# A change to a kernel

A Trainium2 kernel in raw Bass. Each change is traced through the code before it is run; then its result is given, and at the end why.

## The inputs

From the reference program:

~~~python
kernel_name = 'mk_adaln_ffn_d1_seqx_r2_ff45a4'
~~~

The reference program's inputs, by name, type and shape:

~~~text
x: float32 [32, 128, 2048]
cond_128: float32 [32, 128]
fside_S_0: float32 [128]
L0_cond_weight: float32 [128, 32, 9]
L0_cond_c_weight: float32 [128, 128]
L0_ffn_gate: float32 [8, 16]
L0_ffn_kernel: float32 [2048, 2048]
L0_ffn_bias: float32 [2048]
L0_ffn_lora_A: float32 [16, 32, 2048]
L0_ffn_lora_B: float32 [16, 2048, 32]
L0_ffn_lora_A_shared: float32 [32, 2048]
L0_ffn_lora_B_shared: float32 [2048, 32]
~~~

## The kernel

This version passes the check below. Parts that the changes do not touch are left out, as marked.

~~~python
from contextlib import ExitStack
import concourse.bass as bass
from concourse import mybir
F32 = mybir.dt.float32
F32R = mybir.dt.float32r
ALU = mybir.AluOpType
AX_X = mybir.AxisListType.X
P = 128
NS, CH, L = 32, 128, 2048
GR, TAPS = 4, 9
GC = CH // GR
S4 = 4
WIN = 16
HALF = L // 2
# ... lines 15 to 20 left out
NP = NS // 2
# ... lines 22 to 24 left out
QS = NP // 2
# ... lines 26 to 39 left out
ADD_E1, ADD_U2, ADD_L11, ADD_P5, ADD_P5B, ADD_U3_21, ADD_L21, ADD_U3B, ADD_L22, ADD_L12 = range(1, 11)
ADDS = (("E1", 0, 0, None), ("U2", 0, 1, None), (EV_L11, 0, 0, ADD_E1), (EV_P5, 0, 1, ADD_U2), (EV_P5, 1, 1, None),
        ("U3", 1, 0, None), (EV_L21, 1, 0, ADD_U3_21), ("U3", 1, 1, ADD_P5B), (EV_L22, 1, 1, ADD_U3B),
        (EV_L12, 0, 1, ADD_P5))
NADD = len(ADDS)
LAST_ADD = ((ADD_L11, 0, 0), (ADD_L21, 1, 0), (ADD_L22, 1, 1), (ADD_L12, 0, 1))
# ... lines 46 to 53 left out
def build(nc, x, cond, conv_bias, conv_w, c_weight, gate, W, ffn_bias, lora_A, lora_B, lora_As, lora_Bs, out):
# ... lines 55 to 65 left out
    T4_d, T5_d, T6_d, T7_d = (dram(n, (NCH, P, HALF)) for n in ("T4", "T5", "T6", "T7"))
    V4_d, V5_d, V6_d, V7_d = (dram(n, (NCH // 2, P, 512)) for n in ("V4", "V5", "V6", "V7"))
    Z4_d, Z5_d, Z6_d, Z7_d = (dram(n, (NCH // 2, P, 512)) for n in ("Z4", "Z5", "Z6", "Z7"))
    A11_d, A12_d, A22_d = (dram(n, (NP, P, HALF)) for n in ("A11", "A12", "A22"))
    A21_d, S1_d = (dram(n, (NP, P, HALF)) for n in ("A21", "S1"))
    E1_d, U2_d, U3_d, U4_d = (dram(n, (NP, P, HALF)) for n in ("E1", "U2", "U3", "U4"))
    with ExitStack() as ctx:
        def sb(name, shape, dt=F32):
            return ctx.enter_context(nc.sbuf_tensor(name, shape, dt))
        def sem(name):
            return ctx.enter_context(nc.semaphore(name))
        w_hi = sb("w_hi", [P, SLOTS, HALF], F32R)
        w_lo = sb("w_lo", [P, SLOTS, HALF], F32R)
        y_t = sb("y_t", [P, 2, NCH, 2, P], F32R)
        st = sb("st", [P, 4, HALF])
        g = sb("g", [P, 8, HALF])
# ... lines 82 to 86 left out
        b_raw = sb("b_raw", [P, HALF])
        b_hi = sb("b_hi", [P, HALF], F32R)
        b_two = sb("b_two", [P, HALF], F32R)
# ... lines 90 to 105 left out
        W_v = W.rearrange("(w t) (c m) -> c t w m", t=WIN, m=HALF)
# ... lines 107 to 117 left out
        other = [x_raw[:, b * HALF:(b + 1) * HALF] for b in range(2)]
# ... lines 119 to 131 left out
        conv_place = [(xh_flat[:, k * HALF:(k + 1) * HALF], xl_flat[:, k * HALF:(k + 1) * HALF]) for k in range(2)] + [
            (cw_flat[:, 0:HALF], cw_flat[:, HALF:2 * HALF])]
# ... lines 134 to 136 left out
        y_part = [cw_flat[:, 2 * HALF:3 * HALF].rearrange("p (c h o) -> p c h o", h=2, o=P)] + [
# ... lines 138 to 146 left out
        part_src = [{"a11": y[0][:, 0:512], "a12": y[0][:, 512:HALF], "a21": y[1][:, 0:512], "a22": y[1][:, 512:HALF],
                     "S1": s_one, "S3": s_one, "S2": s_two, "S4": s_two} for y in pass_y]
        def second(t, v4, v5, v6, v7):
            return [t[0:4][:, :, 0:512], t[4:8][:, :, 0:512], v4, v6, v5, v7, t[4:8][:, :, 512:HALF]]
# ... lines 151 to 153 left out
        pass_out = [[g[:, 6], g[:, 0]], [g[:, 7], g[:, 1]]]
        bias_rows = [x_raw[:, 0:HALF], g[:, 5]]
# ... lines 156 to 248 left out
        x_lo_ready = sem("x_lo_ready")
        cb_in = [sem("cb_in0"), sem("cb_in1")]
        conv_done = sem("conv_done")
        y_evac = sem("y_evac")
        y_added = sem("y_added")
        yc_out = [sem("yc_out0"), sem("yc_out1")]
        a1_in = [sem("a1_in0"), sem("a1_in1")]
        s1_ready = sem("s1_ready")
        s2_ready = sem("s2_ready")
        other_in = [sem("other_in0"), sem("other_in1")]
        diff_ready = sem("diff_ready")
        s_out = [sem("s_out0"), sem("s_out1")]
        y_in = [sem("y_in0"), sem("y_in1")]
        y_hi_ready = sem("y_hi_ready")
        y_lo_ready = sem("y_lo_ready")
        a_in = sem("a_in")
        as_hi_ready = sem("as_hi_ready")
        a_hi_ready = sem("a_hi_ready")
        a_lo_ready = sem("a_lo_ready")
        ax_done = sem("ax_done")
        ax_upper = sem("ax_upper")
        ax_both = sem("ax_both")
        ax_sum = sem("ax_sum")
        ax_ready = sem("ax_ready")
        ax_hi_ready = sem("ax_hi_ready")
        ax_lo_ready = sem("ax_lo_ready")
        part_out = sem("part_out")
        axp_in = sem("axp_in")
        axs_out = [sem("axs_out0"), sem("axs_out1")]
        ax1_out = sem("ax1_out")
        axj_in = [sem("axj_in0"), sem("axj_in1")]
        axd_ready = sem("axd_ready")
        axd_hi_ready = sem("axd_hi_ready")
        axd_lo_ready = sem("axd_lo_ready")
        axd_out = sem("axd_out")
        axs_in = [sem("axs_in0"), sem("axs_in1")]
        b_in = sem("b_in")
        bsh_in = sem("bsh_in")
        b_hi_ready = sem("b_hi_ready")
        b_lo_ready = sem("b_lo_ready")
        sums_ready = sem("sums_ready")
        pass_ev = sem("pass_ev")
        pass_res = [sem("pass_res0"), sem("pass_res1")]
        pass_copied = sem("pass_copied")
        pass_u = sem("pass_u")
        pass_added = sem("pass_added")
        main_done = sem("main_done")
        lora_done = sem("lora_done")
        evac_act = sem("evac_act")
        evac_dve = sem("evac_dve")
        evac_u = sem("evac_u")
        stage_in = [sem("stage_in0"), sem("stage_in1")]
        stage_out = [sem("stage_out0"), sem("stage_out1")]
        xres_in = [sem("xres_in0"), sem("xres_in1")]
        pre_added = sem("pre_added")
        u2_in = [sem("u2_in0"), sem("u2_in1")]
        u4_out = [sem("u4_out0"), sem("u4_out1")]
        def x_split_wait(eng, v):
            if v == 0:
                eng.wait_ge(x0_lo, GR)
            else:
                eng.wait_ge(x_lo_ready, 2 * v)
        def back(u):
            return u if u < 4 * NP else u - NP
        def evac_no(u):
            return back(u) - NP
        def phase_of(r):
            return 4 if r < QS else 6
        def first_pair(r):
            return phase_of(r) * NP + 2 * (r % QS)
        def y_no(u):
            return u if u < 4 * NP else u + 3 * NP
        def part_no(r, e):
            return 4 * NP + 8 * r + e if r < QS else 9 * NP + 7 * (r - QS) + e
        def part_nos(r, what):
            return part_no(r, PARTS[phase_of(r)].index(what))
        def w_no(f, c):
            return {4: 4 * NCH, 5: 4 * NCH + 14, 6: 5 * NCH + 14}.get(f, NCH * f) + c
        def t_no(f, c):
            return {4: 4 * NCH, 5: 4 * NCH + 12, 6: 5 * NCH + 12}.get(f, NCH * f) + c
        def t_free(f, c):
            n = t_no(f, c)
            return n - 3 if n < 4 * NCH + 16 else n - 1
        def w_slot(f, c):
            return last_slot[c] if f == 5 else (NCH * f + c) % SLOTS
        def pair_stage(F, n):
            return st[:, t_no(F, n) % 4] if n < 12 else xres[n % 2]
        def xres_no(u):
            return u % NP // 2 + (NP // 2 + 2 if u // NP == 5 else 1)
        def has_conv(u):
            return u < NU and u // NP in (0, 2)
        def conv_index(u):
            return u % NP + (NP if u // NP == 2 else 0)
        def outer_apart(v):
            return v not in (0, 1, NP, NP + 1)
        def added_index(v):
            return v - 2 if v < NP else v - 4
        def conv_sample(v):
            return 2 * (v % NP) + v // NP
        def y_index(u):
            return u - NP if u // NP == 1 else u - 2 * NP
        def next_x(u):
            if u in (2 * NP - 3, 2 * NP - 2):
                return NP if u == 2 * NP - 3 else None
            return conv_index(u + 2) if has_conv(u + 2) else None
        def lora_index(u):
# ... lines 355 to 368 left out
            return 0 <= u < NU and u // NP in (0, 2, 3)
        block = ctx.enter_context(nc.Block())
        @block.sync
        def _(sp):
            def load_x(v):
                if v == 1:
                    sp.wait_ge(q0_act, GR)
                    sp.wait_ge(q0_dve, GR)
                else:
                    sp.wait_ge(xq_act, v - 1)
                    sp.wait_ge(xq_dve, v - 1)
                if v == NP:
                    sp.wait_ge(bias_ready, 1)
                sp.dma_start(x_raw[:], x[conv_sample(v)]).then_inc(x_in, 16)
            def load_ctx(v):
                if v >= 2:
                    sp.wait_ge(y_evac, 4 * (v - 1))
                n = conv_sample(v)
                sp.dma_start(ctx_bias[:, v % 2, :], ctx_d[n:n + 1, :].to_broadcast([P, CH])).then_inc(cb_in[v % 2], 16)
            def load_lora_A(k):
                if k == 1:
                    sp.wait_ge(as_done, 1)
                elif k >= 2:
                    sp.wait_ge(w_lo_ready, 2 + 2 * k)
                sp.dma_start(la_raw[k], lora_A[:, k * R8:(k + 1) * R8, :]).then_inc(la_in[k], 16)
            def load_lora_B(q):
                sp.dma_start(lora_B_raw.rearrange("p (n r) -> p n r", r=RANK),
                             lora_B.rearrange("n (q p) r -> q p n r", p=P)[q]).then_inc(lb_raw_in, 16)
            def load_t(f, c):
                n = t_no(f, c)
                if n >= 4:
                    sp.wait_ge(w_lo_ready, t_free(f, c))
                if f == 2 and c == 0:
                    sp.wait_ge(form_out, 64 * NCH)
                sp.dma_start(st[:, n % 4], T_SRC[f][c]).then_inc(t_in[n % 4], 16)
            def load_pair(F, n):
                i, j = divmod(n, 2)
                if n < 12:
                    sp.wait_ge(w_lo_ready, t_free(F, n))
                elif F == 4:
                    sp.wait_ge(s_out[0], 16 * NP)
                    sp.wait_ge(pre_added, NP)
                else:
                    sp.wait_ge(pre_added, 2 * NP + n - 13)
                sp.wait_ge(form_out, 64 * (NCH + (4 if F == 4 else 8)))
                sp.dma_start(pair_stage(F, n).rearrange("p (c m) -> p c m", m=512),
                             PAIR_SRC[F][i][2 * j:2 * j + 2].rearrange("c p m -> p c m")
                             ).then_inc(t_in[t_no(F, n) % 4] if n < 12 else xres_in[n % 2], 16)
            def load_pass_out(r, j):
                F, q = phase_of(r), r % QS
                p = 2 * q + j
                stores = 16 * 2 * NP if F == 4 else 16 * 7 * NP // 2
                if q >= 2:
                    sp.wait_ge(stage_out[j], stores + 32 * (q - 1))
                elif j == 0:
                    sp.wait_ge(stage_out[q], stores)
                elif F == 4:
                    sp.wait_ge(s1_ready, NP)
                    sp.wait_ge(yc_out[0], 16 * NV)
                    sp.wait_ge(yc_out[1], 16 * NV)
                    sp.wait_ge(stage_out[1], stores - 16 + 16 * q)
                else:
                    sp.wait_ge(u4_out[q], 16 * (NP // 2))
                if F == 6:
                    sp.wait_ge(u4_out[p % 2], 16 * (p // 2 + 1))
                sp.dma_start(pass_out[q % 2][j], (U3_d if F == 4 else U4_d)[p]).then_inc(stage_in[j], 16)
            def load_pass_y(r, j):
                q, u = r % QS, first_pair(r) + j
                if r == 1:
                    sp.wait_ge(diff_ready, NP)
                else:
                    sp.wait_ge(y_lo_ready, part_no(r - 1, 0))
                    sp.wait_ge(sums_ready, 4 * (r - 1))
                sp.wait_ge(y_in[j], 16 * (y_index(u) // 2))
                sp.dma_start(pass_y[q % 2][j], (A22_d if r < QS else A12_d)[u % NP]).then_inc(y_in[j], 16)
            def load_pass_ax(r, j):
                q, u = r - QS, first_pair(r)
                if q == 0:
                    sp.wait_ge(lora_done, 2 * NP - 1 + j)
                elif q == 1:
                    sp.wait_ge(ax_done, 4 * NP)
                else:
                    sp.wait_ge(pass_ev, EVS * (r - 2) + (EV_L12, EV_L22)[j])
                sp.wait_ge(axd_out, 16 * NP)
                sp.wait_ge(axs_in[j], 16 * ((u - 5 * NP) // 2))
                sp.dma_start(pass_ax[q % 2][j].bitcast(F32), axs_d[2 * q + j]).then_inc(axs_in[j], 16)
            def load_two_ax(q, j):
                p = 2 * q + j
                if q >= 1:
                    sp.wait_ge(ax_ready, 3 * NP + p - 1)
                    sp.wait_ge(axd_lo_ready, p - 1)
                elif j == 0:
                    sp.wait_ge(ax_ready, 3 * NP)
                else:
                    sp.wait_ge(y_evac, 4 * NV)
                sp.wait_ge(part_out, 16 * (NP + p + 1))
                sp.wait_ge(ax1_out, 16 * NP)
                sp.dma_start(axp_two[j], part_2[p]).then_inc(axj_in[j], 16)
                sp.dma_start(axd_two[j], ax_first[p]).then_inc(axj_in[j], 16)
            def store_two_ax(q, j):
                p = 2 * q + j
                sp.wait_ge(ax_lo_ready, NP + p + 1)
                sp.dma_start(axs_2[p], ax_words[:, j]).then_inc(axs_out[j], 16)
            def store_two_axd(q, j):
                p = 2 * q + j
                sp.wait_ge(axd_lo_ready, p + 1)
                sp.dma_start(axs_d[p], axd_words).then_inc(axd_out, 16)
            def store_pass(r, n):
                F, q = phase_of(r), r % QS
                add, j, h = LAST_ADD[n]
                sp.wait_ge(pass_added, NADD * r + add)
                c0 = h * 512 + (0 if F == 4 else HALF)
                sp.dma_start(out[2 * (2 * q + j) + (1 if F == 4 else 0)][:, c0:c0 + 512],
                             pass_out[q % 2][j][:, h * 512:(h + 1) * 512]).then_inc(stage_out[j], 16)
            def load_a(u):
                f, b = u // NP, u % NP // 2
                if ax_index(u) >= 1:
                    sp.wait_ge(a_lo_ready, ax_index(u) // 2)
                if f in (0, 1) and b == 0:
                    sp.wait_ge(amix_out[f], 16 * 2)
                sp.dma_start(a_raw[:], mixed_A[1 if f in (1, 4) else 0][:, b].rearrange("p k n -> p (k n)")
                             ).then_inc(a_in, 16)
            def load_y(u):
                f, p, b = u // NP, u % NP, u % 2
                if f == 1:
                    sp.wait_ge(yc_out[1], 16 * (p + 1))
                    if p < 2:
                        sp.wait_ge(form_out, 64 * NCH)
                elif f == 3 and p < 2:
                    sp.wait_ge(s2_ready, NP - 1 + p)
                elif f == 4:
                    sp.wait_ge(yc_out[1], 16 * (NP + p + 1))
                elif f == 5:
                    sp.wait_ge(s_out[0], 16 * (p + 1))
                elif f == 6:
                    sp.wait_ge(s_out[1], 16 * NP)
                if f == 5 and p < 2:
                    sp.wait_ge(y_lo_ready, part_no(QS - 1, 0))
                    sp.wait_ge(sums_ready, 4 * (QS - 1))
                elif u - 2 >= NP and (f != 3 or p >= 2):
                    sp.wait_ge(y_lo_ready, y_no(u - 2) + 1)
                src = {1: A12_d, 3: A11_d, 4: A22_d, 5: S1_d, 6: A12_d}[f]
                sp.dma_start(y_in_buf[b], src[p]).then_inc(y_in[b], 16)
            def load_other(u):
                p, b = u % NP, u % 2
                sp.wait_ge(yc_out[0], 16 * (NP + p + 1))
                if p < 2:
                    sp.wait_ge(xq_act, NV - 1)
                    sp.wait_ge(xq_dve, NV - 1)
                else:
                    sp.wait_ge(diff_ready, p - 1)
                sp.dma_start(other[b], A21_d[p]).then_inc(other_in[b], 16)
            def load_stage(u):
                f, p, b = u // NP, u % NP, u % 2
                if f == 5 and p < 2:
                    sp.wait_ge(stage_out[0], 16 * 2 * NP + 32 * (QS - 1 + p))
                else:
                    sp.wait_ge(stage_out[b], 16 * (u // 2 + (NP // 2 if f == 5 else 0)))
                src = {1: E1_d, 2: E1_d, 3: U2_d, 5: U3_d}[f]
                sp.dma_start(stage[b], src[p]).then_inc(stage_in[b], 16)
            def load_xres(u):
                f, p, b = u // NP, u % NP, u % 2
                n = lora_index(u)
                if p >= 2:
                    sp.wait_ge(pre_added, n - 1)
                elif f == 1:
# ... lines 535 to 540 left out
                cols = slice(0, HALF) if f == 1 else slice(HALF, L)
                sp.dma_start(xres[b], x[sample][:, cols]).then_inc(xres_in[b], 16)
            def load_b(u):
                f, b = u // NP, u % NP // 2
                n = b_index(u)
                cols = slice(0, HALF) if f in (1, 4) else slice(HALF, L)
# ... lines 547 to 560 left out
            def load_bias(half):
# ... lines 562 to 566 left out
                row = ffn_bias.rearrange("(a m) -> a m", a=1)[:, half * HALF:(half + 1) * HALF]
                for rows in (R2, R2 + RANK):
                    sp.dma_start(bias_rows[half][rows:rows + 1], row).then_inc(bias_in, 16)
            def load_u2(u):
# ... lines 571 to 573 left out
                else:
                    sp.wait_ge(stage_out[1], 16 * 2 * NP + 32 * (QS - 1 + p))
# ... lines 576 to 584 left out
            def store_stage(u):
# ... lines 586 to 590 left out
                dst = {0: E1_d[p], 1: out[2 * p][:, 0:HALF], 2: U2_d[p], 3: U3_d[p], 5: out[2 * p + 1][:, HALF:L]}[f]
                sp.dma_start(dst, stage[b]).then_inc(stage_out[b], 16)
# ... lines 593 to 739 left out
            for r in range(QS):
                more = r + 1 < QS
                if r >= 1:
                    for n in range(1, 4):
                        store_pass(r - 1, n)
                if more:
                    load_a(first_pair(r + 1))
                    for j in range(2):
                        load_pass_y(r + 1, j)
                    load_b(first_pair(r + 1))
                else:
                    for j in range(2):
                        load_y(5 * NP + j)
                    load_b(5 * NP)
                if 2 <= r < 6:
                    load_t(5, r - 2)
                if r == 1:
                    load_bias(1)
                if more:
                    for j in range(2):
                        load_pass_out(r + 1, j)
                else:
                    load_t(5, 4)
                    load_t(5, 5)
                    load_xres(5 * NP)
                store_two_ax(r, 0)
                store_two_axd(r, 0)
                if more:
                    load_two_ax(r + 1, 0)
                else:
                    load_t(5, 6)
                    load_stage(5 * NP)
                    load_u2(5 * NP)
                store_two_ax(r, 1)
                store_pass(r, 0)
                if not more:
                    load_t(5, 7)
                store_two_axd(r, 1)
                if more:
                    load_two_ax(r + 1, 1)
            for n in range(1, 4):
                store_pass(QS - 1, n)
            for u in range(5 * NP, QU):
                step(u)
            load_b(QU)
            load_pair(6, 10)
            load_pass_ax(QS, 0)
            load_pass_out(QS, 1)
            load_pass_out(QS, 0)
            load_pair(6, 11)
            load_pass_ax(QS, 1)
# ... lines 791 to 799 stand in the diff
                    for j in range(2):
                        load_pass_ax(r + 1, j)
                if r == QS:
                    sp.wait_ge(evac_u, NP)
                    sp.dma_start(U4_d[NP - 1], u2_buf[1]).then_inc(u4_out[1], 16)
                    store_stage(QU - 1)
                if more:
# ... lines 807 to 816 stand in the diff
        @block.gpsimd
        def _(pool):
            V = nc.gpsimd
            V.memset(ident[:], 0.0).then_inc(id_ready, 1)
            pool.wait_ge(id_ready, 1)
            V.affine_select(out=ident[:], in_=ident[:], compare_op=ALU.not_equal, fill=1.0, base=0,
                            pattern=[[-1, P]], channel_multiplier=1).then_inc(id_ready, 1)
            for j in range(NCH):
                if j == 0:
                    pool.wait_ge(aturn_done, 2 * 4)
                    pool.wait_ge(amix_out[0], 16 * 2)
                else:
                    pool.wait_ge(form_out, 64 * j)
                for i, quarter in enumerate((B11, B12, B21, B22)):
                    V.dma_start(g[:, 2 + i], quarter[j]).then_inc(form_in, 16)
                for i, (buf, dst) in enumerate(((5, T7_d), (3, T5_d), (2, T6_d), (4, T4_d))):
                    pool.wait_ge(form_done, 4 * j + i + 1)
                    V.dma_start(dst[j], g[:, buf]).then_inc(form_out, 16)
            b11, b12, b21, b22 = (xq_flat[:, k * 512:(k + 1) * 512] for k in range(4))
            def combine(i, c, src, dst):
                n = NCH + 4 * i + c
                pool.wait_ge(form_out, 64 * n)
                V.dma_start(xq_flat[:, 0:HALF], src[c]).then_inc(form_in, 16)
                V.dma_start(xq_flat[:, HALF:2 * HALF], src[c + 4]).then_inc(form_in, 16)
                pool.wait_ge(form_in, 64 * NCH + 32 * (4 * i + c + 1))
                V.tensor_tensor(b22, b22, b12, ALU.subtract).then_inc(form_done, 1)
                V.tensor_tensor(b12, b12, b11, ALU.subtract).then_inc(form_done, 1)
                pool.wait_ge(form_done, 4 * n + 2)
                V.tensor_tensor(b11, b22, b11, ALU.add).then_inc(form_done, 1)
                pool.wait_ge(form_done, 4 * n + 3)
                V.tensor_tensor(b21, b21, b11, ALU.subtract).then_inc(form_done, 1)
                pool.wait_ge(form_done, 4 * n + 4)
                for buf, to in zip((b22, b12, b11, b21), dst):
                    V.dma_start(to[c], buf).then_inc(form_out, 16)
            pool.wait_ge(x_lo_ready, 2 * (NP - 1))
            pool.wait_ge(pre_added, 4)
            for c in range(NCH // 2):
                combine(0, c, T4_d, (Z7_d, Z5_d, Z6_d, Z4_d))
            pool.wait_ge(form_out, 64 * (NCH + 4))
            V.memset(x_q[:, :, :, 0:1], 0.0).then_inc(edge_zero, 1)
            V.memset(x_q[:, :, :, XW - 1:XW], 0.0).then_inc(edge_zero, 1)
            pool.wait_ge(y_lo_ready, 2 * NP)
            for p in range(NP):
                pool.wait_ge(s2_ready, p + 1)
                V.dma_start(A12_d[p], s2_buf, accum_op=ALU.add).then_inc(s_out[1], 16)
            pool.wait_ge(x_lo_ready, 2 * (NV - 1))
            pool.wait_ge(diff_ready, 4)
            for c in range(NCH // 2):
                combine(1, c, B22, (V7_d, V5_d, V6_d, V4_d))
            for r in range(2 * QS):
                for j in range(2):
                    u = first_pair(r) + j
                    sample, c0 = (2 * (u % NP) + 1, 0) if r < QS else (2 * (u % NP), HALF)
                    pool.wait_ge(stage_in[j], 16 * ((u - NP) // 2 + 1))
                    if r >= 1:
                        pool.wait_ge(pass_added, NADD * (r - 1) + (ADD_E1, ADD_P5B)[j])
                    V.dma_start(pass_out[r % 2][j], x[sample][:, c0:c0 + HALF], accum_op=ALU.add).then_inc(pass_res[j], 16)
        @block.scalar
        def _(act):
            A = nc.scalar
            def split_t(f, c):
                n = t_no(f, c)
                act.wait_ge(t_in[n % 4], 16 * (n // 4 + 1))
                if f == 5:
                    act.wait_ge(pass_ev, EVS * (QS - 1) + (EV_P1, EV_P1, EV_P2, EV_P6, EV_P6, EV_P5, EV_P5, EV_P7)[c])
                elif f >= 2 and c < 3:
                    act.wait_ge(main_done, NP * (f - 1))
                elif f >= 1 and c >= 3:
                    act.wait_ge(w_used, 5 * (f - 1) + c - 2)
                A.copy(w_hi[:, w_slot(f, c)], st[:, n % 4]).then_inc(w_hi_ready, 1)
            def split_pair(F, n):
                if n < 12:
                    act.wait_ge(t_in[t_no(F, n) % 4], 16 * (t_no(F, n) // 4 + 1))
                else:
                    act.wait_ge(xres_in[n % 2], 16 * (NP // 2 + 1 if F == 4 else NP + 2))
                if n < 6:
                    if F == 6:
                        act.wait_ge(pass_ev, EVS * QS)
                    elif n < 3:
                        act.wait_ge(main_done, 3 * NP)
                    else:
                        act.wait_ge(conv_done, 4 * NV)
                elif n < 13:
                    act.wait_ge(w_used, (5 * 3 if F == 4 else 5 * 3 + 7) + n - 5)
                else:
                    act.wait_ge(main_done, 4 * NP if F == 4 else 5 * NP)
                A.copy(pair_w[F][n][0], pair_stage(F, n)).then_inc(w_hi_ready, 1)
            def hi_part(r, e):
                F, q = phase_of(r), r % QS
                n, what = len(PARTS[F]) * q + e, PARTS[F][e]
                if n >= YS:
                    was_q, was_e = divmod(n - YS, len(PARTS[F]))
                    was = PARTS[F][was_e]
                    act.wait_ge(pass_ev, EVS * (r - q + was_q) + READ_BY[was])
                    if F == 4 and was[0] == "a":
                        act.wait_ge(ax_done, 3 * NP + 2 * was_q + int(was[1]))
                elif n == 0:
                    if F == 4:
                        act.wait_ge(conv_done, 4 * NV)
                    else:
                        act.wait_ge(pass_ev, EVS * QS)
                else:
                    last = 4 * NP - 1 if F == 4 else QU - 1
                    act.wait_ge(main_done, back(last) + (0 if n < 3 else 1))
                    if F == 4:
                        act.wait_ge(ax_done, ax_index(last) + (0 if n < 3 else 1))
                if what[0] == "a":
                    j = int(what[1]) - 1
                    act.wait_ge(y_in[j], 16 * (y_index(first_pair(r)) // 2 + 1))
                else:
# ... lines 927 to 932 stand in the diff
                    act.wait_ge(pass_added, NADD * (r - 1) + ADD_E1)
                    act.wait_ge(pass_u, 2 * r - 1)
                else:
                    act.wait_ge(form_out, 64 * (NCH + 8))
                A.copy(e1_buf, pass_bank[EV_P1]).then_inc(pass_copied, 1)
            def x_rearrange_one(gr, r):
                return A.copy(x_q[r * GC:(r + 1) * GC, gr, :, 1:1 + P],
                              x_raw[gr * GC:(gr + 1) * GC, r:L:S4].rearrange("p (w j) -> p j w", j=S4))
            def x_rearrange(v):
                act.wait_ge(x_in, 16 * (v + 1))
                x_split_wait(act, v - 1)
                if v == NP:
                    act.wait_ge(edge_zero, 4)
                for gr in range(2):
                    for r in range(S4):
                        ins = x_rearrange_one(gr, r)
                ins.then_inc(xq_act, 1)
            def x_split_half(i):
                A.copy(x_hi[:, 2 * i:2 * i + 2], x_q[:, 2 * i:2 * i + 2]).then_inc(x_hi_ready, 1)
            def x_split(v):
                act.wait_ge(xq_act, v)
                act.wait_ge(xq_dve, v)
                act.wait_ge(conv_done, 4 * v)
                for i in range(2):
                    x_split_half(i)
            def y_hi(u):
                f, b = u // NP, u % 2
                if f == 5 and u % NP < 2:
                    act.wait_ge(pass_ev, EVS * (QS - 1) + (EV_P7, EV_P3)[b])
                    act.wait_ge(ax_done, 4 * NP)
                elif u >= 2:
                    act.wait_ge(main_done, back(u - 2) + 1)
                    if in_ax(u - 2):
                        act.wait_ge(ax_done, ax_index(u - 2) + 1)
                if f == 0:
                    act.wait_ge(y_evac, 4 * (u + 1))
                    src = g[:, 0]
                elif f == 2:
                    act.wait_ge(s2_ready, u % NP + 1)
                    src = s2_buf
                elif f == 3:
                    act.wait_ge(diff_ready, u % NP + 1)
                    src = y_in_buf[b]
                else:
                    act.wait_ge(y_in[b], 16 * (y_index(u) // 2 + 1))
                    src = y_in_buf[b]
                A.copy(y_buf[b][:, :, 0, :], src.rearrange("p (k o) -> p k o", o=P)).then_inc(y_hi_ready, 1)
            def a_split(u):
                f, p = u // NP, u % NP
                a = ax_index(u)
# ... lines 983 to 990 left out
            def b_split(u):
# ... lines 992 to 996 left out
                elif f in (4, 6) and p == 0:
                    act.wait_ge(lora_done, NP if f == 4 else 2 * NP)
                elif f != 1:
# ... lines 1000 to 1033 left out
            def copy_mixed_A(n):
# ... lines 1035 to 1037 left out
                elif n == 1:
                    act.wait_ge(ctx_out, 16)
                elif n < 4:
# ... lines 1041 to 1052 left out
            def ax_hi(u):
# ... lines 1054 to 1060 left out
                elif u % NP < 2:
# ... lines 1062 to 1137 left out
            def step(u):
                f, p = u // NP, u % NP
                pu, pf = u - 1, (u - 1) // NP
                if pf == 0:
                    act.wait_ge(main_done, u)
                    if pu >= 2:
                        act.wait_ge(stage_out[pu % 2], 16 * (pu // 2))
# ... lines 1145 to 1194 left out
            hi_part(0, 0)
            split_pair(4, 6)
            hi_part(0, 1)
            split_pair(4, 7)
            a_split(4 * NP)
            hi_part(0, 2)
            split_pair(4, 8)
            split_pair(4, 9)
            for r in range(QS):
                u, first, last = first_pair(r), r == 0, r + 1 == QS
                b_split(u)
                if first:
                    hi_part(r, 3)
                hi_part(r, 4)
# ... lines 1209 to 1211 left out
                        split_t(5, c)
                copy_ax(ax_index(u))
                hi_part(r, 5)
                if first:
                    split_pair(4, 10)
                    split_pair(4, 11)
                ax_hi(u)
                axd_hi(u)
                hi_part(r, 6)
                if first:
                    split_pair(4, 12)
                copy_ax(ax_index(u + 1))
                if first:
                    ax_hi(u + 1)
                hi_part(r, 7)
                if first:
                    split_pair(4, 13)
                if not last:
                    hi_part(r + 1, 0)
                if not first:
                    ax_hi(u + 1)
                if not last:
                    a_split(u + 2)
                    for e in range(1, 3):
                        hi_part(r + 1, e)
                else:
                    for c in range(3, 6):
                        split_t(5, c)
                    y_hi(5 * NP)
                axd_hi(u + 1)
                if not last:
                    hi_part(r + 1, 3)
            for c in range(6, 8):
                split_t(5, c)
            for u in range(5 * NP, QU):
                step(u)
            hi_part(QS, 0)
            split_pair(6, 6)
            hi_part(QS, 1)
            split_pair(6, 7)
            hi_part(QS, 2)
            split_pair(6, 8)
            for r in range(QS, 2 * QS):
                first = r == QS
                if first:
                    hi_part(r, 3)
                    split_pair(6, 9)
                else:
                    b_split(first_pair(r))
# ... lines 1261 to 1266 stand in the diff
                hi_part(r, 5)
                if first:
                    split_pair(6, 11)
                    split_pair(6, 12)
                hi_part(r, 6)
# ... lines 1272 to 1279 stand in the diff
            def split_t(f, c):
                w = w_slot(f, c)
                dve.wait_ge(w_hi_ready, w_no(f, c) + 1)
                V.tensor_tensor(w_lo[:, w], st[:, t_no(f, c) % 4], w_hi[:, w].bitcast(F32), ALU.subtract
                                ).then_inc(w_lo_ready, 1)
            def split_pair(F, n):
                dve.wait_ge(w_hi_ready, w_no(F, n) + 1)
                hi, lo = pair_w[F][n]
                V.tensor_tensor(lo, pair_stage(F, n), hi.bitcast(F32), ALU.subtract).then_inc(w_lo_ready, 1)
            def lo_part(r, e):
                F, q = phase_of(r), r % QS
                n = len(PARTS[F]) * q + e
                dve.wait_ge(y_hi_ready, part_no(r, e) + 1)
                V.tensor_tensor(y_part[n % YS][:, :, 1, :], part_src[q % 2][PARTS[F][e]].rearrange("p (k o) -> p k o", o=P),
                                y_part[n % YS][:, :, 0, :].bitcast(F32), ALU.subtract).then_inc(y_lo_ready, 1)
            def quarters(r):
                y = pass_y[r % 2]
                return y[0][:, 0:512], y[0][:, 512:HALF], y[1][:, 0:512], y[1][:, 512:HALF]
            def pass_s1_s2(r):
                a11, a12, a21, a22 = quarters(r)
                for j in range(2):
                    dve.wait_ge(y_in[j], 16 * (y_index(first_pair(r)) // 2 + 1))
                if r == 0:
                    dve.wait_ge(form_out, 64 * (NCH + 8))
                elif r == QS:
                    dve.wait_ge(y_lo_ready, part_no(QS - 1, 8))
                else:
                    dve.wait_ge(y_lo_ready, part_no(r, 0))
                V.tensor_tensor(s_one, a21, a22, ALU.add).then_inc(sums_ready, 1)
                dve.wait_ge(sums_ready, 4 * r + 1)
                V.tensor_tensor(s_two, s_one, a11, ALU.subtract).then_inc(sums_ready, 1)
            def pass_s4(r):
                a11, a12, a21, a22 = quarters(r)
                dve.wait_ge(sums_ready, 4 * r + 2)
                dve.wait_ge(y_lo_ready, part_nos(r, "S2") + 1)
                V.tensor_tensor(s_two, a12, s_two, ALU.subtract).then_inc(sums_ready, 1)
            def pass_s3(r):
                a11, a12, a21, a22 = quarters(r)
                dve.wait_ge(y_lo_ready, part_nos(r, "S1") + 1)
                V.tensor_tensor(s_one, a11, a21, ALU.subtract).then_inc(sums_ready, 1)
            def pass_u2(r):
                dve.wait_ge(pass_ev, EVS * r + EV_P6)
                dve.wait_ge(pass_copied, r + 1)
                if r >= 1:
                    dve.wait_ge(pass_u, 2 * r)
                    dve.wait_ge(pass_added, NADD * (r - 1) + ADD_U2)
                V.tensor_tensor(u2_sum, pass_bank[EV_P6], e1_buf, ALU.add).then_inc(pass_u, 1)
            def pass_u3(r):
                dve.wait_ge(pass_ev, EVS * r + EV_P7)
                dve.wait_ge(pass_u, 2 * r + 1)
                if r >= 1:
                    dve.wait_ge(pass_added, NADD * (r - 1) + ADD_U3B)
# ... lines 1332 to 1334 left out
                V.tensor_tensor(u3_sum, pass_bank[EV_P7], u2_sum, ALU.add).then_inc(pass_u, 1)
            def pass_add(r, n):
                what, j, h, before = ADDS[n - 1]
                half = pass_out[r % 2][j][:, h * 512:(h + 1) * 512]
                if before is None:
                    dve.wait_ge(pass_res[j], 16 * (r + 1))
                else:
                    dve.wait_ge(pass_added, NADD * r + before)
# ... lines 1343 to 1345 left out
                elif what in ("U2", "U3"):
# ... lines 1347 to 1351 left out
                V.tensor_tensor(half, src, half, ALU.add).then_inc(pass_added, 1)
# ... lines 1353 to 1370 left out
            def y_group(v, i):
                gr = GROUPS[i]
                dve.wait_ge(conv_done, 4 * v + i + 1)
                V.tensor_tensor(y_conv[:, :, gr * GC:(gr + 1) * GC], cps[:, gr, :].rearrange("p (t o) -> p t o", o=GC),
                                ctx_bias[:, v % 2, gr * GC:(gr + 1) * GC].unsqueeze(1).to_broadcast([P, WIN, GC]),
                                ALU.add).then_inc(y_added if outer_apart(v) else y_evac, 1)
                if outer_apart(v):
                    ends = y_conv.rearrange("p (a t) o -> p a t o", t=4)[:, 0:4:3, :, gr * GC:(gr + 1) * GC]
                    apart = acc[:, (v + 1 + i // 2) % 2, i % 2, :].rearrange("p (a h t o) -> p a h t o", a=2, h=2, o=GC)
                    for part in range(2):
                        dve.wait_ge(y_added, 2 * GR * added_index(v) + 2 * i + part + 1)
                        V.tensor_tensor(ends, apart[:, :, part], ends, ALU.add).then_inc((y_added, y_evac)[part], 1)
# ... lines 1383 to 1398 left out
            def sums(u):
# ... lines 1400 to 1405 left out
                V.tensor_tensor(s1_buf, g[:, 1], g[:, 0], ALU.add).then_inc(s1_ready, 1)
# ... lines 1407 to 1419 left out
            def form(j, half):
# ... lines 1421 to 1424 left out
                else:
# ... lines 1426 to 1428 left out
                    V.tensor_tensor(g[:, 4], g[:, 4], g[:, 2], ALU.add).then_inc(form_done, 1)
# ... lines 1430 to 1454 left out
            def pre_add(u):
# ... lines 1456 to 1458 left out
                V.tensor_tensor(stage[b], stage[b], xres[b], ALU.add).then_inc(pre_added, 1)
            def evac(u):
# ... lines 1461 to 1469 left out
                V.tensor_tensor(stage[b], acc_flat[b], stage[b], ALU.add).then_inc(evac_dve, 1)
            def sum_ax(u):
# ... lines 1472 to 1474 left out
                V.tensor_tensor(ax_tmp[:], ax_ps[0 if f < 4 else 1 + p % 2], ax_tmp[:], ALU.add).then_inc(ax_both, 1)
# ... lines 1476 to 1484 left out
                if f == 0:
                    V.tensor_tensor(ax[:], ax_tmp[:, 0:P], ax_tmp[:, P:2 * P], ALU.add).then_inc(ax_ready, 1)
                else:
                    V.tensor_tensor(ax_tmp[:, 0:P], ax_tmp[:, 0:P], ax_tmp[:, P:2 * P], ALU.add).then_inc(ax_sum, 1)
# ... lines 1489 to 1493 left out
                    V.tensor_tensor(ax[:], ax_prev[:] if f < 4 else axp_two[p % 2], ax_tmp[:, 0:P], ALU.add
# ... lines 1495 to 1519 left out
            V.tensor_reduce(rep[:], ident[:].rearrange("p (a r) -> p r a", r=R8), AX_X, ALU.add).then_inc(rep_ready, 1)
# ... lines 1521 to 1536 left out
            def copy_turned_A(n):
                i, j = divmod(n, 4)
                h, c0 = j // 2, j % 2 * 4
# ... lines 1540 to 1542 left out
                V.tensor_copy(a_stage[h][:, :, c0 * R8:(c0 + 4) * R8].rearrange("p q (c r) -> p q c r", c=4),
                              cps[:, GROUPS[j], :].rearrange("p (c q r) -> p q c r", c=4, r=R8)).then_inc(aturn_copied, 1)
            def copy_mixed_B(q):
                dve.wait_ge(bmix_upper, q + 1)
                V.tensor_tensor(b_stage, cps[0:NB * R8, 1, :], b_stage, ALU.add).then_inc(bmix_copied, 1)
# ... lines 1548 to 1562 left out
            V.tensor_tensor(ctx_sum, acc[0:NS, 1, 0, 0:CH], bias_bc, ALU.add).then_inc(ctx_ready, 1)
# ... lines 1564 to 1603 left out
            V.tensor_copy(b_two[R2:P, :], ax_tmp[R2:P, 0:1].to_broadcast([R2, HALF])).then_inc(btwo_zero, 1)
# ... lines 1605 to 1628 left out
            def evac_u4(pu):
# ... lines 1630 to 1634 left out
                V.tensor_tensor(u2_buf[pu % 2], acc_flat[pu % 2], u2_buf[pu % 2], ALU.add).then_inc(evac_u, 1)
# ... lines 1636 to 1710 left out
            for r in range(QS):
# ... lines 1712 to 1719 left out
                if not first:
                    pass_add(r, ADD_E1)
# ... lines 1722 to 1748 left out
                if first:
                    pass_add(r, ADD_E1)
# ... lines 1751 to 1757 left out
                pass_add(r, ADD_P5B)
# ... lines 1759 to 1787 left out
            for r in range(QS, 2 * QS):
# ... lines 1789 to 1807 left out
                else:
                    pass_add(r, ADD_E1)
# ... lines 1810 to 1816 left out
                if first:
# ... lines 1818 to 1820 left out
                    pass_add(r, ADD_E1)
# ... lines 1822 to 1826 left out
                pass_add(r, ADD_P5B)
# ... lines 1828 to 1840 left out
        def _(pe):
# ... lines 1842 to 1851 left out
            def conv(v):
                for i, gr in enumerate(GROUPS):
# ... lines 1854 to 1857 left out
                    elif i == 0:
# ... lines 1859 to 1871 left out
                    elif v in (NP, NP + 1) and i == 0:
# ... lines 1873 to 1912 left out
            def ax_part(u):
# ... lines 1914 to 1919 left out
                elif u == 2 * NP - 1:
# ... lines 1921 to 1971 left out
            def product(u):
# ... lines 1973 to 1981 left out
                if u >= 2:
                    if u - 2 < NP:
                        pe.wait_ge(evac_act, u - 1)
                    elif u - 2 in STEPS:
                        pe.wait_ge(evac_dve, evac_no(u - 2) + 1)
                    else:
                        pe.wait_ge(pass_added, NADD * (QS - 1) + (ADD_L21, NADD)[b])
                        pe.wait_ge(pass_u, 2 * QS)
                for c in range(NCH):
# ... lines 1991 to 2003 left out
                    elif p == NP - 1 and c < (7 if f in (3, 5) else 5):
# ... lines 2005 to 2055 left out
            def pass_product(r, i, ev, joined=False):
                F, q = phase_of(r), r % QS
# ... lines 2058 to 2085 left out
            def pass_lora(r, j, h, ev, alone=False):
                F, q, u = phase_of(r), r % QS, first_pair(r) + j
# ... lines 2088 to 2099 left out
            def bank_out(r, n):
                if r >= 1:
                    pe.wait_ge(pass_added, NADD * (r - 1) + n)
# ... lines 2103 to 2105 left out
            def one_pass(r):
                F, first = phase_of(r), r % QS == 0
# ... lines 2108 to 2130 left out
                bank_out(r, ADD_P5B)
# ... lines 2132 to 2175 left out
~~~

## The check

Each version is built for the chip and then run in the instruction-level simulator with its race detector on. The run must end, and the outputs must be finite and agree with the reference within bounds. A version can fail by a data race, a semaphore race, a deadlock, NaN or inf, wrong values, a read of memory that it has not written, or a refusal by the build. The simulator fills memory that was never written with NaN and refuses most reads of bytes that still belong to an earlier tile. The race detector takes semaphore waits and drains, with what follows from them, as order. Queue order serves between TensorE's matmuls and transposes, except in the row-tile case below; on another engine it does not order a compute instruction's write after an earlier compute instruction's read, whatever the distance. It also counts as data races, when nothing orders them, two engines on one PSUM bank and 32-partition quadrant, reads included; two matmuls from different row tiles of one tiling mode into one bank and quadrant; and two Pool instructions in which different Q7 cores both read or both write the same 16 partitions, the cores being counted from each operand's start partition. A wait on an engine's compute instruction covers its earlier compute instructions. Most reads of SBUF or PSUM bytes last written under another tensor's name are refused, padding included.

## Change 1, to the kernel above

~~~diff
--- before.py
+++ after.py
@@ -791,9 +791,6 @@
             load_pair(6, 13)
             for r in range(QS, 2 * QS):
                 more = r + 1 < 2 * QS
-                if r > QS:
-                    store_pass(r - 1, 2)
-                    store_pass(r - 1, 3)
                 if more:
                     for j in range(2):
                         load_pass_y(r + 1, j)
@@ -807,10 +804,6 @@
                     load_b(first_pair(r + 1))
                     for j in range(2):
                         load_pass_out(r + 1, j)
-                store_pass(r, 0)
-                store_pass(r, 1)
-            store_pass(2 * QS - 1, 2)
-            store_pass(2 * QS - 1, 3)
             for b in range(2):
                 sp.wait_ge(stage_out[b], 16 * 7 * NP // 2 + 32 * QS)
                 sp.wait_ge(u4_out[b], 16 * (NP // 2))
@@ -927,6 +920,13 @@
                     act.wait_ge(sums_ready, 4 * r + SUM_NO[what])
                 A.copy(y_part[n % YS][:, :, 0, :], part_src[q % 2][what].rearrange("p (k o) -> p k o", o=P)
                        ).then_inc(y_hi_ready, 1)
+            def store_pass(r, n):
+                F, q = phase_of(r), r % QS
+                add, j, h = LAST_ADD[n]
+                act.wait_ge(pass_added, NADD * r + add)
+                c0 = h * 512 + (0 if F == 4 else HALF)
+                act.dma_start(out[2 * (2 * q + j) + (1 if F == 4 else 0)][:, c0:c0 + 512],
+                             pass_out[q % 2][j][:, h * 512:(h + 1) * 512]).then_inc(stage_out[j], 16)
             def pass_copy(r):
                 act.wait_ge(pass_ev, EVS * r + EV_P1)
                 if r >= 1:
@@ -1261,6 +1261,9 @@
                 hi_part(r, 4)
                 if first:
                     b_split(first_pair(r))
+                else:
+                    store_pass(r - 1, 2)
+                    store_pass(r - 1, 3)
                 pass_copy(r)
                 if first:
                     split_pair(6, 10)
@@ -1272,8 +1275,14 @@
                 if first:
                     split_pair(6, 13)
                 if r + 1 < 2 * QS:
-                    for e in range(4):
+                    for e in range(3):
                         hi_part(r + 1, e)
+                store_pass(r, 0)
+                store_pass(r, 1)
+                if r + 1 < 2 * QS:
+                    hi_part(r + 1, 3)
+            store_pass(2 * QS - 1, 2)
+            store_pass(2 * QS - 1, 3)
         @block.vector
         def _(dve):
             V = nc.vector
~~~

### Trace

1. Hunks in order.
 - SP loop, top: `store_pass(r - 1, 2)` and `(r - 1, 3)` for r > QS are removed. They touch `pass_out`, `out`, `pass_added`, `stage_out`.
 - SP loop, bottom: `store_pass(r, 0)`, `(r, 1)` and the two stores after the loop are removed. The final waits on `stage_out[b]` stay.
 - Scalar block: a new `store_pass` with the same indices, waiting on and issued by `act`, still with `then_inc(stage_out[j], 16)`.
 - Scalar loop, middle: stores (r-1, 2) and (r-1, 3) enter before `pass_copy(r)` when r is not first.
 - Scalar loop, end: hi_parts 0..2 of r+1, then stores (r, 0) and (r, 1), then hi_part(r+1, 3). The last two stores follow the loop.

2. Legality and names. `LAST_ADD`, `NADD`, `phase_of`, `pass_out`, `stage_out` and `out` are all defined outside the engine blocks. A plain DMA from the ACT queue is a hardware-generated one, and the copy has no cast, accumulate or transpose. The shapes match the ones SP used: [128, 512] each side. SP keeps its own `store_pass` for r < QS. Nothing is refused here.

3. Do the stores see finished sums? Numbers: `LAST_ADD` gives n=0 (add 3, j=0, h=0), n=1 (add 7, j=1, h=0), n=2 (add 9, j=1, h=1), n=3 (add 10, j=0, h=1). For r=8, store 0 waits `pass_added` >= 83, store 1 >= 87, store 2 >= 89, store 3 >= 90. For r=15 they are 153, 157, 159, 160. Each half's last add is the one waited on. The data read is ordered behind its writer by `act.wait_ge(pass_added, NADD * r + add)`.

4. Can the ACT queue now block itself? Stores (r, 0) and (r, 1) stand behind hi_part(r+1, 0..2) and in front of hi_part(r+1, 3). A cycle would need Vector to run lo_part(r+1, 3) before add 7 of r, since `lo_part` waits on `y_hi_ready`. The Vector lines after `pass_add(r, ADD_P5B)` are left out, so this place cannot be decided. Stores (r-1, 2) and (r-1, 3) stand before `pass_copy(r)`; adds 9 and 10 of r-1 belong to the earlier pass, and nothing printed makes them need the copy of pass r.

5. Now the waits that the removed stores leave on SP. The reader of `stage_out` in this loop is `load_pass_out`, with F=6 and `stores` = 16*7*16//2 = 896:
 `if q >= 2: sp.wait_ge(stage_out[j], stores + 32 * (q - 1))`.
 Each pass adds 32 to each `stage_out[j]`: two stores of 16. For j=0 these are n=0 and n=3; for j=1, n=1 and n=2.
 The load writes `pass_out[q % 2][j]`, the buffer of pass q-2, so it must follow both stores of that pass.

6. Before the change, trip r=9 on SP: stores (8, 2) and (8, 3), later `load_pass_out(10, j)`, then stores (9, 0) and (9, 1). For load 10, q=2 and the target is 896+32 = 928. At that wait, stores of pass 8 were the last ones issued; those of pass 9 came later on the same sequencer, behind the wait. So 928 could be reached only by pass 8's increments.

7. After the change, trip r=9: ACT issues (8, 2) and (8, 3) after hi_part(9, 4), then pass_copy(9), the remaining hi_parts, hi_part(10, 0..2), and then (9, 0) once `pass_added` >= 93. SP independently reaches the wait for 928.
 Could store (9, 0) add to `stage_out[0]` while store (8, 3) is still in flight? The value is 912 with store (8, 3) outstanding; 16 from store (9, 0) makes 928 as well.
 The Trainium skill's DMA page says that completion is not FIFO per issuing engine, and that two DMAs in flight on one semaphore can pass a wait before the earlier has landed. The shared ACT queue therefore gives no order.

8. Does another chain force store (8, 3) to finish before store (9, 0) issues? Candidates:
 - `pass_added` >= 93 needs pass 9's adds into `pass_out[1]`, filled by `load_pass_out(9, j)`. With q=1 that load waits on `stage_out[1]` >= 896 for j=0 and on `u4_out` otherwise. Neither covers pass 8's stores.
 - hi_part(10, 0..2) waits on `y_in`, `sums_ready` or `pass_ev`. `load_pass_y(10, j)` stands on SP before `load_pass_out(10, j)`, and waits on `y_lo_ready`, `sums_ready` and `y_in`; no `stage_out` there.
 - `store_pass` on ACT waits on `pass_added` only.
 - Pool's accumulate for pass 10 comes after load 10, and is not needed by pass 9's add 3.
 No printed line orders the two. ACT issues store (9, 0) without SP having passed its wait.

9. Consequence of passing early: `load_pass_out(10, 0)` writes all 1024 columns of `pass_out[0][0]` (`g[:, 6]`), while store (8, 3) reads columns 512..1023 of it. A data race lies behind the same event. Its cause is that the wait for 928 can be met by pass 9's increment instead of pass 8's.

10. The same shape elsewhere. For j=1, stores (8, 2) and (9, 1) both feed `stage_out[1]` around 928. A middle trip, r=12: load 13 has q=5, target 896+128 = 1024, and stores (11, 3) and (12, 0) mix. The last load, pass 15 in trip 14, has target 896+192 = 1088, with stores (13, 3) and (14, 0). Earlier still, load (9, 0) waits `stage_out[1]` >= 896 while ACT's store (8, 1) can be issued; SP's `store_stage(QU - 1)` is issued just before that load, and whether it counts there rests partly on left-out lines.

11. The end waits: `16 * 7 * NP // 2 + 32 * QS` = 896+256 = 1152 is the full total for each j, so mixing does no harm there. Pass 15's stores beside pass 14's are harmless for that reason.

12. Weighing. Values and addresses of the stores are right and the operands legal. The deadlock question of step 4 stays undecided for lack of lines. The certain fault on printed lines is the cumulative `stage_out[j]` wait on SP, which lost the program order that kept the next pass's stores behind it. Expected: the detector reports a semaphore race on `stage_out` around passes 8 to 10, with the data race on `pass_out` as its result.

Verdict before the run: it fails with a semaphore race (chance of passing: 17 in 100).

### Result

The version failed with a semaphore race.

~~~text
SemaphoreRace: Activation (I-4627) increments semaphore 241:stage_out1 from 896 to 912 and is not ordered after SP (I-1977)'s wait for it >= 896, which can be met by SP (I-1972) (incremented it to 896) and also by this update: on hardware the wait may pass after either.
~~~

## Trying a fix

Step 10 found this: I-4627 fits ACT's store (8, 1), I-1977 `load_pass_out(9, 0)`'s wait for 896, I-1972 likely `store_stage(QU - 1)`. Steps 7 and 10 name the later trips. Each pass's first store per `stage_out[j]` must follow all earlier increments; one wait there mends every trip.

~~~diff
--- before.py
+++ after.py
@@ -925,4 +925,6 @@
                 add, j, h = LAST_ADD[n]
                 act.wait_ge(pass_added, NADD * r + add)
+                if n < 2:
+                    act.wait_ge(stage_out[j], 16 * 7 * NP // 2 + 32 * q)
                 c0 = h * 512 + (0 if F == 4 else HALF)
                 act.dma_start(out[2 * (2 * q + j) + (1 if F == 4 else 0)][:, c0:c0 + 512],
~~~

Stores 0 and 1 open their semaphores in each pass, so waiting for 896 + 32 * q puts every later increment behind those that SP's waits count. The awaited stores stand earlier on ACT, or on SP behind loads that need only earlier hi_parts. The new risk is a stall before `hi_part(r + 1, 3)`; the Vector order of step 4, partly left out, could still hide a deadlock. No total changes, so passing is likely. Chance of passing: 82 in 100.

The patched version failed with a semaphore race.

~~~text
SemaphoreRace: SP (I-2003) increments semaphore 238:stage_in0 from 672 to 688 and is not ordered after Pool (I-2461)'s wait for it >= 672, which can be met by SP (I-1978) (incremented it to 672) and also by this update: on hardware the wait may pass after either.
~~~

### A second try, on top of the first

The run no longer reports `stage_out`; another fault now shows. Pool waits `stage_in[0]` >= 16 * ((98 - 16) // 2 + 1) = 672 for pass 9, counting `load_pass_out(9, 0)` (SP I-1978); `load_pass_out(10, 0)` (SP I-2003) raises it to 688. Before change 1, store (8, 0) stood behind load (9, 0) on SP's queue, so 928 on `stage_out[0]` likely implied that load's completion: the Trainium skill's DMA page makes a semaphore increment land after the same DMA engine's earlier writes. On ACT's queue that store implies nothing. A repair must put each load's increment behind the previous load's. `load_pass_out` covers both j and every trip; `load_pass_y` and `load_pass_ax` already wait on their own semaphores so.

~~~diff
--- before.py
+++ after.py
@@ -432,4 +432,5 @@
                 if F == 6:
                     sp.wait_ge(u4_out[p % 2], 16 * (p // 2 + 1))
+                    sp.wait_ge(stage_in[j], 16 * ((first_pair(r) - NP) // 2))
                 sp.dma_start(pass_out[q % 2][j], (U3_d if F == 4 else U4_d)[p]).then_inc(stage_in[j], 16)
             def load_pass_y(r, j):
~~~

For pass 10 the new wait is 16 * 42 = 672, met only when load (9, j) has landed, so the increment to 688 follows what Pool counted. Pass 8 waits for 640, its total before the load. The awaited loads are already issued, so no cycle arises. The remaining risk is `load_b`, whose waits are left out and may have leaned on the same queue order; passing remains likelier than not. Chance of passing: 77 in 100.

The patched version passed the check.

The pass confirms both waits together in the simulator; it was not run on a chip. The patch cures both faults. It gives up an overlap: store (9, 0) waits for store (8, 3), which reads another buffer. The first try's claim that its loads "need only earlier hi_parts" is false: `load_pass_ax` waits for `ax_done`, and `sp.wait_ge(evac_u, NP)` also stands before `store_stage(QU - 1)`. Both tries say "must" of one order, but an increment ordered after the wait itself would be safe as well.

## Why change 1 failed

An increment that a wait did not count is safe when it is ordered after that wait, or after the increments that the wait counted.

Before the change SP issued `store_pass(r, 0)` and `store_pass(r, 1)` after `load_pass_out(r + 1, j)`, so the increments of `stage_out` came behind the wait. On ACT their own wait is on `pass_added`, which does not put them behind that wait on SP.

The second fault falls under the same rule. Issuing two loads in order on SP does not order their completions, so each load's increment has to be ordered after the load before it or after Pool's wait; the patch does the first. Earlier, a later store on SP's queue likely carried that order.

A chip can be harmed. The Trainium skill's DMA page warns that another DMA's early completions can fill a shared count. The load could then overwrite bytes still being stored; for the pair first reported, the stage buffer's place is left out.

The trace in hindsight. The forecast was right about the first fault. Step 5 decided it, by asking what the removed stores left on SP's `stage_out` waits, and step 10 named the place reported. Steps 6 to 9 followed the same mechanism to 928, a later place that the first message does not reach. The sums recount: 912 + 16 = 928, then 1024, 1088 and 1152.

Step 10 left open whether `store_stage(QU - 1)` counts; the message shows an SP increment to 896, likely that one. Step 4 rested on left-out Vector lines; the patched version keeps ACT's order of stores and hi_parts and ran to its end, so no deadlock showed there.

Of the order that the stores' place on SP had given to other lines, the trace examined only the waits on `stage_out`. It did not ask what their place on SP's queue had given the loads, and so missed the fault on `stage_in`, which change 1 also set off.

To carry over. When DMA stores move to another issuing engine but keep their cumulative semaphore, check every wait on that semaphore, on whichever engine: the moved increments may now meet it in place of the ones it meant. Check also which completions on the old queue those stores had vouched for.
